# A change to a kernel

A Trainium2 kernel in raw Bass for eight cores. Each change is traced through the code before it is run; then its result is given, and at the end why.

## The inputs

The reference program's inputs, by name, type and shape, before any split over the cores:

~~~text
L0_attn_a_x: float32 [2, 2048, 256]
L0_attn_a_wq: float32 [256, 48]
L0_attn_a_wk: float32 [256, 48]
L0_attn_a_wv: float32 [256, 256]
L0_attn_a_wo: float32 [256, 256]
L0_attn_a_head_dirs: float32 [16, 3]
L0_attn_a_scale: float32 [1]
L0_attn_b_w_qkv: float32 [768, 256]
L0_attn_b_b_qkv: float32 [768]
L0_attn_b_w_out: float32 [256, 256]
L0_attn_b_b_out: float32 [256]
L0_ffn_router_w: float32 [256, 8]
L0_ffn_router_b: float32 [8]
L0_ffn_expert_w: float32 [8, 256, 256]
L0_ffn_expert_b: float32 [8, 256]
~~~

## The kernel

This version passes the check below. Parts that the changes do not touch are left out, as marked.

~~~python
from contextlib import ExitStack
import numpy as np
import concourse.bass as bass
from concourse import mybir
F32 = mybir.dt.float32
BF16 = mybir.dt.bfloat16
ALU = mybir.AluOpType
ACT = mybir.ActivationFunctionType
AX = mybir.AxisListType.X
ds = bass.ds
P = 128
N_CORES = 8
B, T, C, H = 2, 2048, 256, 16
HD = C // H
KC = C // P
NT = T // P
CH = 4
NCH = NT // CH
CW = CH * P
# ... lines 20 to 22 left out
OWN_TILES = OWN // P
CHUNK_STEPS = 3
LN_EPS = 1e-5
MASKED = -1e30
BANK = 512
A_TERMS = [(0, 0), (0, 1), (0, 2), (1, 0), (1, 1), (2, 0)]
A_D = 4
A_ROWS = A_D * len(A_TERMS)
# ... lines 31 to 33 left out
RING1, RING2 = 3, 3
# ... lines 35 to 37 left out
PAIRS = NT // 2
# ... lines 39 to 42 left out
    def __init__(self, eng, sem, base=0):
        self.eng, self.sem, self.base, self.n = eng, sem, base, 0
# ... lines 45 to 48 left out
def hybrid_kernel(nc, io):
    with ExitStack() as whole:
        def sb(name, shape, dt=F32, ctx=whole):
            return ctx.enter_context(nc.sbuf_tensor(name, shape, dt))
        def ps(name, shape, dt=F32, ctx=whole):
            return ctx.enter_context(nc.psum_tensor(name, shape, dt))
        VO = sb("VO", [P, H, NT, HD])
# ... lines 56 to 58 left out
        X = sb("X", [P, NT, C])
        own_out = X[:, CH:CH + OWN_TILES, :]
        parts_a = {s: nc.dram_tensor(f"parts_a_{s}", [H, len(A_TERMS), A_D, T], BF16).ap() for s in "qk"}
        parts_b = {s: nc.dram_tensor(f"parts_b_{s}", [H, 3, HD, T], BF16).ap() for s in "qk"}
# ... lines 63 to 65 left out
        def chunk_stats(link, n, scratch):
# ... lines 67 to 76 left out
            link(nc.vector.tensor_scalar(RS[:, ds(n * CH, CH)], meanvar[:, :, 1], LN_EPS, None, ALU.add))
        def normalise_tile(out, tile):
            return nc.vector.tensor_scalar(out, X[:, ds(tile, 1), :].rearrange("p a n -> p (a n)"),
                                           MEAN[:, ds(tile, 1)], RS[:, ds(tile, 1)], ALU.subtract, ALU.mult)
        def rstd_stage(name):
            with ExitStack() as ctx:
                rooted = ctx.enter_context(nc.semaphore(name + "_rooted"))
                with nc.Block() as block:
                    @block.scalar
                    def _(act):
                        nc.scalar.activation(RS[:], RS[:], ACT.Sqrt).then_inc(rooted, 1)
                    @block.vector
                    def _(dve):
                        dve.wait_ge(rooted, 1)
                        nc.vector.reciprocal(RS[:], RS[:])
        def buffers_a(ctx):
            q1 = [sb(f"aa_q1_{i}", [P, T], BF16, ctx=ctx) for i in range(2)]
            k1 = [sb(f"aa_k1_{i}", [P, T], BF16, ctx=ctx) for i in range(2)]
            q2 = [sb(f"aa_q2_{i}", [P, T], BF16, ctx=ctx) for i in range(2)]
            k2 = [sb(f"aa_k2_{i}", [P, T], BF16, ctx=ctx) for i in range(2)]
            vst = [sb(f"aa_vst{i}", [P, NT, 32], ctx=ctx) for i in range(2)]
            upper = sb("aa_upper", [P, BANK], ctx=ctx)
            identb = sb("aa_identb", [P, P], BF16, ctx=ctx)
            mparts = sb("aa_mparts", [P, P], BF16, ctx=ctx)
# ... lines 101 to 109 stand in the diff
                st = stats_scratch("pa", ctx)
                wqk = sb("pa_wqk", [P, KC, 112], ctx=ctx)
                wv = sb("pa_wv", [P, KC, C], ctx=ctx)
                spread = sb("pa_spread", [112, P], ctx=ctx)
                qscale = sb("pa_qscale", [P, 1], ctx=ctx)
                xn = sb("pa_xn", [P, CH, C], ctx=ctx)
                xnT = [sb(f"pa_xnT{i}", [P, KC, CW], ctx=ctx) for i in range(2)]
# ... lines 117 to 127 stand in the diff
                normed, transposed, xnT_ready = sem("normed"), sem("transposed"), sem("xnT_ready")
                v_ready, v_taken, q_ready, q_taken = sem("v_ready"), sem("v_taken"), sem("q_ready"), sem("q_taken")
                z_ready, z_taken, split, stored = sem("z_ready"), sem("z_taken"), sem("split"), sem("stored")
                cleared = sem("cleared")
                with nc.Block() as block:
                    @block.sync
                    def _(sp):
                        def load_rows(c):
                            sp.dma_start(X[:, c * CH:(c + 1) * CH, :],
                                         io["x"][c * CW:(c + 1) * CW].rearrange("(t p) c -> p t c", p=P)).then_inc(x_in[c], 16)
# ... lines 138 to 146 left out
                        sp.dma_start(own[:], io["own"]).then_inc(later_in, 16)
                        sp.dma_start(wo[:], io["wo"].rearrange("(k p) n -> p k n", p=P)).then_inc(later_in, 16)
                        sp.wait_ge(cleared, 1)
                        sp.dma_start(upper[:, BANK - P:], io["masks"][0]).then_inc(later_in, 16)
                        n_store = 2 * len(A_TERMS)
                        def store(c, which):
# ... lines 153 to 163 stand in the diff
                            store(c, 2)
                        sp.wait_ge(stored, NCH * n_store * 16)
                        sp.wait_ge(later_in, 48)
                    @block.gpsimd
# ... lines 168 to 174 stand in the diff
                        for v in vst:
                            link(nc.gpsimd.memset(v[:], 0.0))
                            nc.gpsimd.memset(v[:, :, HD], 1.0)
                        nc.gpsimd.memset(mparts[:].bitcast(mybir.dt.uint32), 0)
                        nc.gpsimd.memset(zeros[:], 0.0)
                        nc.gpsimd.memset(rsum[:], 0.0)
                        pool.wait_ge(ident_in, 16)
                        nc.gpsimd.tensor_copy(identb[:], identf[:])
                    @block.vector
                    def _(dve):
# ... lines 185 to 187 left out
                        def normalise(n):
                            dve.wait_ge(rooted, n + 1)
                            scales = RS[:, ds(n * CH, CH)]
                            nc.vector.reciprocal(scales, scales).then_inc(scales_ready, 1)
                            dve.wait_ge(scales_ready, n + 1)
# ... lines 193 to 198 stand in the diff
                        for n in range(NCH):
                            if n + 1 < NCH:
# ... lines 201 to 216 stand in the diff
                            act.wait_ge(stat_steps, (n + 1) * CHUNK_STEPS)
                            scales = RS[:, ds(n * CH, CH)]
                            nc.scalar.activation(scales, scales, ACT.Sqrt).then_inc(rooted, 1)
                        def copy_turned(n, par):
                            act.wait_ge(transposed, n + 1)
                            nc.scalar.activation(xnT[par][:], psT[:], ACT.Copy).then_inc(xnT_ready, 1)
# ... lines 223 to 225 left out
                        root(1)
                        for n in range(NCH):
                            if n + 1 < NCH:
# ... lines 229 to 242 stand in the diff
                            pe.wait_ge(xnT_ready, n)
                            for t in range(CH):
                                pe.wait_ge(normed, n * CH + (t + 1))
# ... lines 246 to 251 stand in the diff
                        for n in range(NCH):
                            tokens = xnT[n % 2]
                            pe.wait_ge(xnT_ready, n + 1)
                            pe.wait_ge(q_taken, n)
                            for k in range(KC):
                                last = nc.tensor.matmul(psQ[0:112, :], wqk[:, k, :], tokens[:, k, :], start=(k == 0), stop=(k == KC - 1))
                            last.then_inc(q_ready, 1)
# ... lines 259 to 265 stand in the diff
                                for k in range(KC):
# ... lines 267 to 272 stand in the diff
            m0 = max(0, -(-(first_tile - strip) // CH))
            if m0 >= CH:
                return None
            moving = weights.rearrange("p (m j n) -> p m j n", j=CH, n=P)[:, m0:, strip, :]
# ... lines 277 to 283 stand in the diff
            first_unit = {i: n for n, (i, _, _) in reversed(list(enumerate(units2)))}
            last_unit = {i: n for n, (i, _, _) in enumerate(units2)}
            pt_bufs = 4
# ... lines 287 to 297 stand in the diff
                mrow = sb("aa_mrow", [3 * NT, P], BF16, ctx=ctx)
                u = sb("aa_u", [P, BANK], ctx=ctx)
                ps1 = [ps(f"aa_ps1_{i}", [P, BANK], ctx=ctx) for i in range(RING1)]
                ps2 = [ps(f"aa_ps2_{i}", [P, BANK], ctx=ctx) for i in range(RING2)]
                acc = ps("aa_acc", [P, BANK], ctx=ctx)
                psT = ps("aa_psT", [P, CH, P], ctx=ctx)
                psM = psT[:, 0, :].bitcast(BF16)[:, 0:P]
# ... lines 305 to 311 stand in the diff
                m_turned, m_row, m_in = sem("m_turned"), sem("m_row"), sem("m_in")
                v_copied, acc_copied = sem("v_copied"), sem("acc_copied")
                u_turned, normalised = sem("u_turned"), sem("normalised")
                summed, max_steps = sem("summed"), sem("max_steps")
                max_links, split_links = CH, 5
                def all_steps(eng, step):
                    for head in range(H):
                        step(head, head % 2, head // 2)
                def at_first(s):
                    return s == 0
                def has_head(s, n):
                    return s + n < H
# ... lines 324 to 338 stand in the diff
                        load(2, q1[0], k1[0], 0, in1[0])
                        load_max(0, 0)
                        def step(s, par, half):
                            if has_head(s, 3):
                                sp.wait_ge(ready1, n1 * (s + 2))
                                load(s + 3, q1[1 - par], k1[1 - par], 0, in1[1 - par])
                            if has_head(s, 1):
                                load_max(s + 1, 1 - par)
                            if has_head(s, 2):
                                sp.wait_ge(ready2, n2 * (s + 1))
                                load(s + 2, q2[par], k2[par], SIDE2, in2[par])
                        all_steps(sp, step)
                    @block.vector
                    def _(dve):
                        link = Linked(dve, exchanged)
                        def own_chunk_first(chunk, kept):
# ... lines 355 to 357 left out
                            for c in range(1, NCH):
                                mine = own[:, c:c + 1]
# ... lines 360 to 366 left out
                        def normalise(head):
                            dve.wait_ge(u_turned, head + 1)
                            nc.vector.reciprocal(rsum[:], u_view[:, :, :, HD]).then_inc(summed, 1)
                            dve.wait_ge(summed, head + 1)
                            nc.vector.tensor_tensor(head_out(head), u_view[:, :, :, 0:HD],
# ... lines 372 to 386 stand in the diff
                                steps(nc.vector.tensor_tensor(pmax[:, 0, CH * c:], pmax[:, 0, CH * c:], pmax[:, c, CH * c:], ALU.max))
                            dve.wait_ge(split, head * split_links)
                            steps(nc.vector.tensor_scalar(negmax[:], pmax[:, 0, :], -1.0, None, ALU.mult))
                        for head in range(H):
                            maxima(head)
# ... lines 392 to 396 left out
                        own_chunk_first(out_of(slice(0, H - 1)), kept_out[:, 0:H - 1, :])
                        normalise(H - 1)
                        dve.wait_ge(normalised, H)
                        own_chunk_first(out_of(slice(H - 1, H)), kept_out[:, H - 1:H, :])
                    @block.gpsimd
                    def _(pool):
# ... lines 403 to 409 left out
                        def copy_values(head, par):
                            src = VO[:, ds(head, 1), :, :].rearrange("p a t d -> p (a t) d")
                            nc.gpsimd.tensor_copy(vst[par][:, :, 0:HD], src).then_inc(v_copied, 1)
                        def split_max(head):
                            pool.wait_ge(max_steps, head * max_links + max_links)
                            pool.wait_ge(m_turned, head)
                            high, mid, low = (mparts[:, i * NT:(i + 1) * NT] for i in range(3))
# ... lines 417 to 424 left out
                        def step(s, par, half):
# ... lines 426 to 435 left out
                    def _(act):
                        def copy_acc(head):
                            act.wait_ge(pv_done, head * NT + NT)
                            act.wait_ge(u_turned, head)
                            nc.scalar.activation(u[:], acc[:], ACT.Copy).then_inc(acc_copied, 1)
                        def copy_max_row(head):
                            act.wait_ge(m_turned, head + 1)
                            act.wait_ge(m_in, head * 16)
                            nc.scalar.activation(mrow[:], psM[0:3 * NT, :], ACT.Copy).then_inc(m_row, 1)
                        copy_max_row(0)
                        def step(s, par, half):
                            for n, (i, c0, c1) in enumerate(units2):
# ... lines 448 to 454 left out
                                base = c1 - BANK
                                nc.scalar.activation(pt[i % pt_bufs][:, c0:c1], ps2[(s * n2 + n) % RING2][:, c0 - base:],
                                                     ACT.Exp).then_inc(exped, 1)
                        all_steps(act, step)
                        copy_acc(H - 1)
                    @block.tensor
                    def _(pe):
# ... lines 462 to 468 stand in the diff
                            nc.tensor.matmul(ps1[number % RING1][:, 0:c1 - c0], q1[head % 2][rows, i * P:(i + 1) * P], k1[head % 2][rows, c0:c1],
                                             start=True, stop=True).then_inc(ready1, 1)
                        def scores2(head, par, n, rows):
                            i, c0, c1 = units2[n]
                            number = head * n2 + n
                            if number >= RING2:
                                pe.wait_ge(exped, number - RING2 + 1)
                            nc.tensor.matmul(ps2[number % RING2][:, c0 - (c1 - BANK):], k2[par][rows, i * P:(i + 1) * P], q2[par][rows, c0:c1],
                                             start=True, stop=True).then_inc(ready2, 1)
                        def product(head, par, i):
# ... lines 479 to 484 left out
                            for j in range(CH):
                                mm = times_values(acc, j, vst[par][:, i, :], pt[i % pt_bufs][:], i, (i == 0, i == NT - CH + j))
# ... lines 487 to 492 left out
                                last = nc.tensor.transpose(psT[:, m, :], u[:, m * P:(m + 1) * P], identf[:])
                            last.then_inc(u_turned, 1)
                        def turn_max(head):
# ... lines 496 to 502 stand in the diff
                            scores1(number, whole)
                        def step(s, par, half):
                            pe.wait_ge(in2[par], half * 32 + 32)
                            pe.wait_ge(m_in, s * 16 + 16)
                            n, columns = min(ahead1 + s * n1, H * n1), 0
                            for m, (i, c0, c1) in enumerate(units2):
                                columns += c1 - c0
                                share = min(ahead1 + s * n1 + n1 * columns // sum(b - a for _, a, b in units2), H * n1)
                                scores2(s, par, m, half2 if n < H * n1 else whole)
# ... lines 512 to 536 left out
        def out_project_stage(name, w_name, b_name, load_next, n_chunks, w_early=None):
            with ExitStack() as ctx:
                def sem(n):
                    return ctx.enter_context(nc.semaphore(f"{name}_{n}"))
# ... lines 541 to 551 left out
                with nc.Block() as block:
                    @block.sync
                    def _(sp):
# ... lines 555 to 559 left out
                    if by_head:
                        @block.scalar
                        def _(act):
# ... lines 563 to 570 left out
                    def _(pe):
# ... lines 572 to 599 left out
                    def _(dve):
# ... lines 601 to 606 left out
                        def back(c):
# ... lines 608 to 612 left out
                            nc.vector.tensor_tensor(x_chunk, psY[c % 2][:], x_chunk, ALU.add).then_inc(added, 1)
# ... lines 614 to 622 left out
        def ffn_weights(name, ctx):
# ... lines 624 to 628 left out
            w_in = ctx.enter_context(nc.semaphore(f"{name}_w_in"))
            def load(sp):
                for k in range(KC):
                    sp.dma_start(ew[:, k, :, :], io["expert_w"][:, k * P:(k + 1) * P, :].rearrange("e p d -> p e d")).then_inc(w_in, 16)
                sp.dma_start(eb[:], io["expert_b"]).then_inc(w_in, 16)
                sp.dma_start(rw[:], io["router_w"].rearrange("(k p) n -> p k n", p=P)).then_inc(w_in, 16)
                sp.dma_start(rb[:], io["router_b"]).then_inc(w_in, 16)
                sp.dma_start(countdown[:], io["countdown"]).then_inc(w_in, 16)
            return (ew, eb, rw, rb, countdown, w_in), load
        def ffn_stage(name, weights, n_chunks, stats_after, load_next=None):
            ew, eb, rw, rb, countdown, w_in = weights
            HALF = NE // 2
            with ExitStack() as ctx:
                def sem(n):
                    return ctx.enter_context(nc.semaphore(f"{name}_{n}"))
# ... lines 644 to 671 left out
                with nc.Block() as block:
                    if load_next is not None:
                        @block.sync
                        def _(sp):
                            load_next(sp)
                    @block.scalar
                    def _(act):
                        def copy_turned(n, par):
                            act.wait_ge(turned, n + 1)
                            nc.scalar.activation(xnT[par][:], psT[:], ACT.Copy).then_inc(xnT_ready, 1)
                        def chunk(n, par, more):
# ... lines 683 to 685 left out
                            nc.scalar.activation(gateT[:], psG, ACT.Copy).then_inc(gateT_ready, 1)
# ... lines 687 to 692 left out
                    def _(pe):
# ... lines 694 to 700 left out
                        def expert_unit(n, par, u):
                            t, half = u // 2, u % 2
# ... lines 703 to 736 left out
                    def _(dve):
# ... lines 738 to 742 left out
                        def route(n):
# ... lines 744 to 747 left out
                            nc.vector.tensor_tensor(logit[:], logit[:], over_experts(top[:]), ALU.subtract).then_inc(shifted, 1)
# ... lines 749 to 759 left out
                        def chunk(n, more):
                            route(n)
                            link = Linked(dve, x_steps, n * x_links)
                            for u in range(units):
                                t, half = u // 2, u % 2
# ... lines 765 to 781 left out
        def project_b_weights(ctx):
            w = sb("pb_w", [P, KC, 3 * C], ctx=ctx)
            bias = sb("pb_bias", [P, 3 * C], ctx=ctx)
            w_in = ctx.enter_context(nc.semaphore("pb_w_in"))
            def load(sp):
                sp.dma_start(w[:], io["w_qkv"].rearrange("(k p) n -> p k n", p=P)).then_inc(w_in, 16)
                sp.dma_start(bias[:], io["b_qkv"]).then_inc(w_in, 16)
            return (w, bias, w_in), load
        def buffers_b(ctx):
# ... lines 791 to 795 left out
            vst = sb("ab_vst", [P, NT, 32], ctx=ctx)
            first_in = ctx.enter_context(nc.semaphore("ab_first_in"))
# ... lines 798 to 801 left out
        def load_q_stack(engine, q, head, cols, done):
            row = 0
            for part, terms in Q_RUNS:
                src = parts_b["q"][head:head + 1, part, :, cols].broadcast_to([terms, HD, cols.stop - cols.start])
                engine.dma_start(q[row:row + terms * HD, cols], src).then_inc(done, 16)
                row += terms * HD
        def load_k_stack(engine, k, head, cols, done):
            row = 0
            for terms in K_RUNS:
                src = parts_b["k"][head:head + 1, 0:terms, :, cols].rearrange("a e d t -> (a e d) t")
                engine.dma_start(k[row:row + terms * HD, cols], src).then_inc(done, 16)
                row += terms * HD
        def ffn_and_project_b_stage(ffn, proj, stacks_b):
            q0, k0, two, minus_one, per_right, vst, first_in = stacks_b
            ew, eb, rw, rb, countdown, f_in = ffn
            w, bias, w_in = proj
            PAIRS_E, HB = NE // 2, 2 * C // P
# ... lines 819 to 824 left out
            with ExitStack() as ctx:
                def sem(n):
                    return ctx.enter_context(nc.semaphore(f"fp_{n}"))
# ... lines 828 to 842 left out
                rest = sb("pb_rest", [P, HB, CW], ctx=ctx)
                part = [sb(f"pb_part{i}", [P, HB, CW], BF16, ctx=ctx) for i in range(3)]
# ... lines 845 to 858 left out
                high, mid, low, stored = sem("high"), sem("mid"), sem("low"), sem("stored")
                cleared = sem("cleared")
# ... lines 861 to 876 left out
                with nc.Block() as block:
                    @block.sync
                    def _(sp):
                        for r in range(NCH):
                            if r == NCH - 1:
                                sp.wait_ge(stored, r * n_stores * 16)
                                sp.wait_ge(cleared, 2)
                                most = slice(0, r * CW)
                                load_q_stack(sp, q0, 0, most, first_in)
                                load_k_stack(sp, k0, 0, most, first_in)
                            for i, made in enumerate((high, mid, low)):
                                for blk in range(HB):
                                    sp.wait_ge(made, HB * r + blk + 1)
                                    heads = (blk % 2) * (H // 2)
                                    dst = parts_b["qk"[2 * blk // HB]][heads:heads + H // 2, i, :, ds(r * CW, CW)]
                                    sp.dma_start(dst, part[i][:, blk, :]).then_inc(stored, 16)
                        sp.wait_ge(stored, NCH * n_stores * 16)
                        load_q_stack(sp, q0, 0, slice((NCH - 1) * CW, T), first_in)
                    @block.gpsimd
                    def _(pool):
# ... lines 897 to 901 left out
                        for r in range(NCH):
                            for blk in range(HB):
                                pool.wait_ge(mid, HB * r + blk + 1)
                                pool.wait_ge(stored, r * (n_stores * 16))
                                nc.gpsimd.tensor_tensor(part[2][:, blk, :], rest[:, blk, :], part[1][:, blk, :],
                                                        ALU.subtract).then_inc(low, 1)
                    @block.scalar
                    def _(act):
                        def copy_turned_f(n):
                            act.wait_ge(turnedF, n + 1)
                            nc.scalar.activation(xnTF[n % 2][:], psT[:], ACT.Copy).then_inc(xnTF_ready, 1)
                        def copy_turned_b(m):
                            act.wait_ge(turnedB, m + 1)
                            nc.scalar.activation(xnTB[:], psT[:], ACT.Copy).then_inc(xnTB_ready, 1)
# ... lines 916 to 927 left out
                        def high_part(r, blk):
                            this = r * W_UNITS + R_AT + blk
                            act.wait_ge(w_ready, this + 1)
                            act.wait_ge(stored, r * (n_stores * 16))
                            nc.scalar.activation(part[0][:, blk, :], psW[this % RING_W][:], ACT.Copy).then_inc(high, 1)
                        def mid_part(r, blk):
                            act.wait_ge(w_taken, r * W_UNITS + R_AT + blk + 1)
                            nc.scalar.activation(part[1][:, blk, :], rest[:, blk, :], ACT.Copy).then_inc(mid, 1)
                        copy_turned_f(0)
                        for n in range(NCH + 2):
# ... lines 938 to 959 left out
                            if n < NCH:
                                act.wait_ge(gates_turned, n + 1)
                                nc.scalar.activation(gateT[:], psG, ACT.Copy).then_inc(gateT_ready, 1)
# ... lines 963 to 969 left out
                        act.wait_ge(stored, NCH * n_stores * 16)
                        load_k_stack(act, k0, 0, slice((NCH - 1) * CW, T), first_in)
                    @block.tensor
                    def _(pe):
# ... lines 974 to 1090 left out
                    def _(dve):
# ... lines 1092 to 1104 left out
                        def shift_logits(n):
# ... lines 1106 to 1109 left out
                            nc.vector.tensor_tensor(logit[:], logit[:], over_experts(top[:]), ALU.subtract).then_inc(shifted, 1)
# ... lines 1111 to 1137 left out
                        def take_qk(m, t):
                            this = m * W_UNITS + QK_AT + t
                            dve.wait_ge(w_ready, this + 1)
                            nc.vector.tensor_tensor(qk[m % 2][:, t, :], psW[this % RING_W][:], bias[:, 0:2 * C], ALU.add).then_inc(w_taken, 1)
# ... lines 1142 to 1149 left out
                        def take_rest(r, blk):
                            this = r * W_UNITS + R_AT + blk
                            dve.wait_ge(high, r * HB + blk + 1)
                            if r > 0:
                                dve.wait_ge(low, (r - 1) * HB + blk + 1)
                            nc.vector.tensor_tensor(rest[:, blk, :], psW[this % RING_W][:], part[0][:, blk, :],
                                                    ALU.subtract).then_inc(w_taken, 1)
                        def sum_squares(m):
                            dve.wait_ge(unit_ready, 2 * m)
                            for j, group in enumerate(square_groups(m)):
                                dve.wait_ge(squared, m + j + 1)
                                tiles = square[:, group, :].rearrange("p t (h d) -> p (t h) d", d=HD)
                                nc.vector.tensor_reduce(norm[:, group.start * 2 * H:group.stop * 2 * H], tiles, AX, ALU.add).then_inc(summed, 1)
# ... lines 1163 to 1241 left out
        def attention_b_stage(stacks_b):
# ... lines 1243 to 1246 left out
            q0, k0, two, minus_one, per_right, vst, first_in = stacks_b
# ... lines 1248 to 1257 left out
            with ExitStack() as ctx:
                def sem(name):
                    return ctx.enter_context(nc.semaphore("ab_" + name))
# ... lines 1261 to 1266 left out
                rsum = sb("ab_rsum", [P, OWN_TILES], ctx=ctx)
# ... lines 1268 to 1276 left out
                cleared, stacks_in = sem("cleared"), [first_in, sem("stacks_in1")]
# ... lines 1278 to 1287 left out
                def number(head, kind, n):
# ... lines 1289 to 1298 left out
                with nc.Block() as block:
                    @block.sync
                    def _(sp):
                        def load(head):
                            load_q_stack(sp, qs[head % 2], head, slice(0, T), stacks_in[head % 2])
                            load_k_stack(sp, ks[head % 2], head, slice(0, T), stacks_in[head % 2])
                        sp.wait_ge(cleared, 2)
                        load(1)
                        for h in range(2, H):
                            sp.wait_ge(c_ready, number(h - 1, "cosines", 0))
                            load(h)
                    @block.tensor
                    def _(pe):
                        def unit(head, kind, n):
# ... lines 1313 to 1315 left out
                            for a in range(2):
# ... lines 1317 to 1320 left out
                                cols = ds(q0 + a * BANK, BANK)
# ... lines 1322 to 1378 left out
                    def _(dve):
                        def clip_cosines(head, p):
                            if head > 0:
                                dve.wait_ge(pv_done, (head - 1) * PAIRS + p + 1)
                            for n in range(p * per_pair, (p + 1) * per_pair):
                                dve.wait_ge(c_ready, number(head, "cosines", n) + 1)
# ... lines 1385 to 1387 left out
                        def pair_signs(head, p):
                            dve.wait_ge(c_taken, number(head, "cosines", (p + 1) * per_pair))
                            nc.vector.tensor_scalar(neg[:, 2 * p:2 * p + 2, :], f[:, 2 * p:2 * p + 2, :], 0.0, ONE8,
                                                    ALU.is_lt, ALU.mult).then_inc(neg_ready, 2)
                        def tangents(head, p):
                            dve.wait_ge(rooted, head * PAIRS + p + 1)
                            for n in range(p * per_pair, (p + 1) * per_pair):
                                dve.wait_ge(c_ready, number(head, "numerators", n) + 1)
# ... lines 1396 to 1544 left out
    for half in (0, 64):
# ... lines 1546 to 1552 left out
    row, col = np.indices((P, P))
    upper = np.where(col > row, MASKED, 0.0).astype(f)
# ... lines 1555 to 1568 left out
        own = np.zeros((P, NCH), np.int32)
# ... lines 1570 to 1585 left out
~~~

## The check

Each version is built for the chip and then run in the instruction-level simulator with its race detector on. The run must end, and the outputs must be finite and agree with the reference within bounds. A version can fail by a data race, a semaphore race, a deadlock, NaN or inf, wrong values, a read of memory that it has not written, or a refusal by the build. The simulator fills memory that was never written with NaN and refuses most reads of bytes that still belong to an earlier tile.

## Change 1, to the kernel above

~~~diff
--- before.py
+++ after.py
@@ -101,9 +101,18 @@
             zeros = sb("aa_zeros", [P, NT], ctx=ctx)
             rsum = sb("aa_rsum", [P, CH, CH], ctx=ctx)
             own = sb("aa_own", [P, NCH], mybir.dt.int32, ctx=ctx)
-            return q1, k1, q2, k2, vst, upper, identb, mparts, zeros, rsum, own
+            pmax = sb("aa_pmax", [P, CH, NT], ctx=ctx)
+            ready1, taken1 = ctx.enter_context(nc.semaphore("aa_ready1")), ctx.enter_context(nc.semaphore("aa_taken1"))
+            return q1, k1, q2, k2, vst, upper, identb, mparts, zeros, rsum, own, pmax, ready1, taken1
+        UNITS1 = [(i, c, min(c + BANK, (i + 1) * P)) for i in range(NT) for c in range(0, (i + 1) * P, BANK)]
+        N_EARLY = sum(i < NT - CH for i, _, _ in UNITS1)
+        def row_maximum(scores, i, c0, c1, upper, pmax):
+            most = pmax[:, c0 // BANK, i:i + 1]
+            if c1 == (i + 1) * P:
+                return nc.vector.tensor_tensor_reduce(scores, scores, upper[:, BANK - (c1 - c0):], 1.0, 2 * MASKED, ALU.add, ALU.max, most)
+            return nc.vector.tensor_reduce(most, scores, AX, ALU.max)
         def project_a_stage(buffers, wo):
-            q1, k1, q2, k2, vst, upper, identb, mparts, zeros, rsum, own = buffers
+            q1, k1, q2, k2, vst, upper, identb, mparts, zeros, rsum, own, pmax, ready1, taken1 = buffers
             with ExitStack() as ctx:
                 def sem(name):
                     return ctx.enter_context(nc.semaphore("pa_" + name))
@@ -117,11 +126,14 @@
                 qk3 = sb("pa_qk3", [112, CW], ctx=ctx)
                 z = sb("pa_z", [P, CW], ctx=ctx)
                 rest = sb("pa_rest", [P, CW], ctx=ctx)
-                part = [sb(f"pa_part{i}", [P, CW], BF16, ctx=ctx) for i in range(3)]
+                part = [[sb(f"pa_part{i}_{g}", [P, CW], BF16, ctx=ctx) for i in range(3)] for g in range(2)]
                 psT = ps("pa_psT", [P, KC, CW], ctx=ctx)
                 psV = ps("pa_psV", [P, CH, C], ctx=ctx)
                 psQ = ps("pa_psQ", [P, CW], ctx=ctx)
                 psZ = ps("pa_psZ", [P, CW], ctx=ctx)
+                psS = [ps(f"pa_psS{i}", [P, BANK], ctx=ctx) for i in range(2)]
+                first_in = sem("first_in")
+                rows_of = [[n for n, (i, _, _) in enumerate(UNITS1) if i // CH == c] for c in range(NCH - 1)]
                 x_in = [sem(f"x_in{c}") for c in range(NCH)]
                 ident_in, weights_in, later_in = sem("ident_in"), sem("weights_in"), sem("later_in")
                 stat_steps, rooted, scales_ready = sem("stat_steps"), sem("rooted"), sem("scales_ready")
@@ -153,11 +165,20 @@
                             for s, half in (("q", 0), ("k", 1)):
                                 for j, terms in enumerate(A_TERMS):
                                     if terms[half] == which:
-                                        src = part[which][64 * half:64 * half + 64, :]
+                                        src = part[c % 2][which][64 * half:64 * half + 64, :]
                                         sp.dma_start(parts_a[s][0:H, j, :, ds(c * CW, CW)], src).then_inc(stored, 16)
+                        def load_first_head(c):
+                            cols = ds(c * CW, CW)
+                            for side, dst in (("q", q1[0]), ("k", k1[0])):
+                                src = parts_a[side][0:1, :, :, cols].rearrange("a e r t -> (a e r) t")
+                                sp.dma_start(dst[0:A_ROWS, cols], src).then_inc(first_in, 16)
+                        sp.wait_ge(cleared, 3)
                         for c in range(0, NCH):
                             sp.wait_ge(z_taken, c * 3 + 2)
                             store(c, 0)
+                            if c > 0:
+                                sp.wait_ge(stored, c * n_store * 16)
+                                load_first_head(c - 1)
                             sp.wait_ge(z_taken, c * 3 + 3)
                             store(c, 1)
                             sp.wait_ge(split, c * 3 + 3)
@@ -168,7 +189,9 @@
                     def _(pool):
                         link = Linked(pool, cleared)
                         link(nc.gpsimd.memset(upper[:], 0.0))
-                        for stack in q1 + k1 + q2:
+                        for stack in (q1[0], k1[0]):
+                            link(nc.gpsimd.memset(stack[:].bitcast(mybir.dt.uint32), 0))
+                        for stack in (q1[1], k1[1], q2[0], q2[1]):
                             nc.gpsimd.memset(stack[:].bitcast(mybir.dt.uint32), 0)
                         for stack in k2:
                             nc.gpsimd.memset(stack[:], 1.0)
@@ -193,6 +216,12 @@
                             dve.wait_ge(transposed, n)
                             for t in range(CH):
                                 normalise_tile(xn[:, t, :], n * CH + t).then_inc(normed, 1)
+                        def maxima(c):
+                            dve.wait_ge(later_in, 48)
+                            for n in rows_of[c]:
+                                dve.wait_ge(ready1, n + 1)
+                                i, c0, c1 = UNITS1[n]
+                                row_maximum(psS[n % 2][:, 0:c1 - c0], i, c0, c1, upper, pmax).then_inc(taken1, 1)
                         statistics(0)
                         normalise(0)
                         statistics(1)
@@ -201,16 +230,20 @@
                                 normalise(n + 1)
                             dve.wait_ge(q_ready, n + 1)
                             nc.vector.tensor_copy(qk3[:], psQ[0:112, :]).then_inc(q_taken, 1)
+                            high, mid, low = part[n % 2]
+                            dve.wait_ge(z_taken, n * 3 + 2)
+                            nc.vector.tensor_tensor(rest[:], z[:], high[:], ALU.subtract).then_inc(split, 1)
                             dve.wait_ge(v_ready, n + 1)
                             for t in range(CH):
                                 dst = VO[:, :, n * CH + t, :]
                                 nc.vector.tensor_copy(dst, psV[:, t, :].rearrange("p (h d) -> p h d", h=H)).then_inc(v_taken, 1)
+                            dve.wait_ge(z_taken, n * 3 + 3)
+                            nc.vector.tensor_tensor(low[:], rest[:], mid[:], ALU.subtract).then_inc(split, 2)
                             if n + 2 < NCH:
                                 statistics(n + 2)
-                            dve.wait_ge(z_taken, n * 3 + 2)
-                            nc.vector.tensor_tensor(rest[:], z[:], part[0][:], ALU.subtract).then_inc(split, 1)
-                            dve.wait_ge(z_taken, n * 3 + 3)
-                            nc.vector.tensor_tensor(part[2][:], rest[:], part[1][:], ALU.subtract).then_inc(split, 2)
+                            if n >= 2:
+                                maxima(n - 2)
+                        maxima(NCH - 2)
                     @block.scalar
                     def _(act):
                         def root(n):
@@ -229,14 +262,18 @@
                                 act.wait_ge(v_ready, n)
                                 copy_turned(n + 1, (n + 1) % 2)
                             act.wait_ge(z_ready, n + 1)
-                            act.wait_ge(stored, n * (2 * len(A_TERMS) * 16))
+                            if n >= 1:
+                                act.wait_ge(split, n * 3 - 2)
                             nc.scalar.activation(z[:], psZ[:], ACT.Copy, scale=qscale[:]).then_inc(z_taken, 1)
+                            high, mid, _low = part[n % 2]
                             act.wait_ge(z_taken, n * 3 + 1)
-                            nc.scalar.activation(part[0][:], z[:], ACT.Copy).then_inc(z_taken, 1)
+                            if n >= 2:
+                                act.wait_ge(stored, (n - 1) * (2 * len(A_TERMS) * 16))
+                            nc.scalar.activation(high[:], z[:], ACT.Copy).then_inc(z_taken, 1)
+                            act.wait_ge(split, n * 3 + 1)
+                            nc.scalar.activation(mid[:], rest[:], ACT.Copy).then_inc(z_taken, 1)
                             if n + 2 < NCH:
                                 root(n + 2)
-                            act.wait_ge(split, n * 3 + 1)
-                            nc.scalar.activation(part[1][:], rest[:], ACT.Copy).then_inc(z_taken, 1)
                     @block.tensor
                     def _(pe):
                         def turn(n):
@@ -246,6 +283,14 @@
                                 for k in range(KC):
                                     last = nc.tensor.transpose(psT[:, k, t * P:(t + 1) * P], xn[:, t, k * P:(k + 1) * P], identf[:])
                             last.then_inc(transposed, 1)
+                        def scores(c):
+                            pe.wait_ge(first_in, 32 * (c + 1))
+                            for n in rows_of[c]:
+                                if n >= 2:
+                                    pe.wait_ge(taken1, n - 1)
+                                i, c0, c1 = UNITS1[n]
+                                nc.tensor.matmul(psS[n % 2][:, 0:c1 - c0], q1[0][:, i * P:(i + 1) * P], k1[0][:, c0:c1],
+                                                 start=True, stop=True).then_inc(ready1, 1)
                         pe.wait_ge(ident_in, 16)
                         turn(0)
                         pe.wait_ge(weights_in, 64)
@@ -259,7 +304,8 @@
                             if n + 1 < NCH:
                                 turn(n + 1)
                             pe.wait_ge(q_taken, n + 1)
-                            pe.wait_ge(z_taken, n * 3)
+                            if n >= 1:
+                                pe.wait_ge(z_taken, n * 3 - 2)
                             nc.tensor.matmul(psZ[:], spread[:], qk3[:], start=True, stop=True).then_inc(z_ready, 1)
                             pe.wait_ge(v_taken, n * CH)
                             for t in range(CH):
@@ -267,6 +313,9 @@
                                     last = nc.tensor.matmul(psV[:, t, :], tokens[:, k, t * P:(t + 1) * P], wv[:, k, :],
                                                             start=(k == 0), stop=(k == KC - 1))
                             last.then_inc(v_ready, 1)
+                            if n >= 2:
+                                scores(n - 2)
+                        scores(NCH - 2)
         def head_out(head):
             return VO[:, ds(head, 1), :, :].rearrange("p a (m j) d -> p (a m) j d", j=CH)
         def times_values(acc, strip, values, weights, first_tile, stop):
@@ -277,7 +326,7 @@
             return nc.tensor.matmul(acc[32 * strip:32 * strip + 32, m0 * P:BANK], values, moving,
                                     start=stop[0], stop=stop[1], skip_group_check=True)
         def attention_a_stage(buffers):
-            units1 = [(i, c, min(c + BANK, (i + 1) * P)) for i in range(NT) for c in range(0, (i + 1) * P, BANK)]
+            units1 = UNITS1
             units2 = [(i, max(i * P, c), c + BANK) for i in range(NT) for c in range(0, T, BANK) if c + BANK > i * P]
             n1, n2 = len(units1), len(units2)
             ahead1 = n1 + n1 // 2
@@ -287,11 +336,10 @@
             with ExitStack() as ctx:
                 def sem(name):
                     return ctx.enter_context(nc.semaphore("aa_" + name))
-                q1, k1, q2, k2, vst, upper, identb, mparts, zeros, rsum, own = buffers
+                q1, k1, q2, k2, vst, upper, identb, mparts, zeros, rsum, own, pmax, ready1, taken1 = buffers
                 kept_rows = sb("aa_kept_rows", [P, CH * C], ctx=ctx)
                 kept_out = sb("aa_kept_out", [P, H, CH * HD], ctx=ctx)
                 pt = [sb(f"aa_pt{i}", [P, T], ctx=ctx) for i in range(pt_bufs)]
-                pmax = sb("aa_pmax", [P, CH, NT], ctx=ctx)
                 negmax = sb("aa_negmax", [P, NT], ctx=ctx)
                 mrest = sb("aa_mrest", [P, NT], ctx=ctx)
                 word = sb("aa_word", [P, 1], ctx=ctx)
@@ -305,7 +353,6 @@
                 u_view = psT[:].rearrange("p m (j e) -> p m j e", j=CH)
                 causal, exchanged = sem("causal"), sem("exchanged")
                 in1, in2 = [sem("in1_0"), sem("in1_1")], [sem("in2_0"), sem("in2_1")]
-                ready1, taken1 = sem("ready1"), sem("taken1")
                 ready2, exped = sem("ready2"), sem("exped")
                 pv_done = sem("pv_done")
                 split = sem("split")
@@ -324,15 +371,15 @@
                 with nc.Block() as block:
                     @block.sync
                     def _(sp):
-                        def load(head, q, k, row, done):
+                        def load(head, q, k, row, done, cols=slice(0, T)):
                             for side, dst in (("q", q), ("k", k)):
-                                src = parts_a[side][ds(head, 1)].rearrange("a e r t -> (a e r) t")
-                                sp.dma_start(dst[row:row + A_ROWS, :], src).then_inc(done, 16)
+                                src = parts_a[side][head:head + 1, :, :, cols].rearrange("a e r t -> (a e r) t")
+                                sp.dma_start(dst[row:row + A_ROWS, cols], src).then_inc(done, 16)
                         def load_max(head, par):
                             sp.wait_ge(m_row, head + 1)
                             sp.dma_start(q2[par][SIDE2 + A_ROWS:SIDE2 + A_K, :].rearrange("a (t n) -> a t n", n=P), mrow[:]).then_inc(m_in, 16)
-                        for g in range(2):
-                            load(g, q1[g], k1[g], 0, in1[g])
+                        load(0, q1[0], k1[0], 0, in1[0], slice((NCH - 1) * CW, T))
+                        load(1, q1[1], k1[1], 0, in1[1])
                         for g in range(2):
                             load(g, q2[g], k2[g], SIDE2, in2[g])
                         sp.wait_ge(ready1, n1)
@@ -372,15 +419,11 @@
                                                     rsum[:].unsqueeze(3).broadcast_to([P, CH, CH, HD]),
                                                     ALU.mult).then_inc(normalised, 1)
                         def maxima(head):
-                            for n, (i, c0, c1) in enumerate(units1):
+                            for n in range(N_EARLY if head == 0 else 0, n1):
+                                i, c0, c1 = units1[n]
                                 dve.wait_ge(ready1, head * n1 + (n + 1))
-                                scores, most = ps1[(head * n1 + n) % RING1][:, 0:c1 - c0], pmax[:, c0 // BANK, i:i + 1]
-                                if c1 == (i + 1) * P:
-                                    step = nc.vector.tensor_tensor_reduce(scores, scores, upper[:, BANK - (c1 - c0):],
-                                                                          1.0, 2 * MASKED, ALU.add, ALU.max, most)
-                                else:
-                                    step = nc.vector.tensor_reduce(most, scores, AX, ALU.max)
-                                step.then_inc(taken1, 1)
+                                scores = ps1[(head * n1 + n) % RING1][:, 0:c1 - c0]
+                                row_maximum(scores, i, c0, c1, upper, pmax).then_inc(taken1, 1)
                             dve.wait_ge(taken1, head * n1 + n1)
                             steps = Linked(dve, max_steps, head * max_links)
                             for c in range(1, CH):
@@ -462,7 +505,7 @@
                         def scores1(number, rows):
                             head, n = divmod(number, n1)
                             i, c0, c1 = units1[n]
-                            if n == 0:
+                            if n == 0 or number == N_EARLY:
                                 pe.wait_ge(in1[head % 2], head // 2 * 32 + 32)
                             if number >= RING1:
                                 pe.wait_ge(taken1, number - RING1 + 1)
@@ -496,7 +539,7 @@
                             pe.wait_ge(split, head * split_links + split_links)
                             nc.tensor.transpose(psM, mparts[:], identb[:]).then_inc(m_turned, 1)
                         half1, half2, whole = slice(0, HALF_ROWS), slice(SIDE2, SIDE2 + HALF_ROWS), slice(0, P)
-                        for number in range(n1 + NT // 2):
+                        for number in range(N_EARLY, n1 + NT // 2):
                             scores1(number, whole)
                         turn_max(0)
                         for number in range(n1 + NT // 2, ahead1):
~~~

### Trace

1. Hunks in order.
- Buffers: `pmax`, `ready1`, `taken1` move into `buffers_a`; `UNITS1`, `N_EARLY` and `row_maximum` are new.
- Project stage: `part` becomes two sets of three; `psS` (two banks), `first_in` and `rows_of` are added.
- SP: `store` reads `part[c % 2]`; `load_first_head` is new; a `cleared` wait of 3 and a `stored` wait inside the loop are added.
- Pool: the memsets of `q1[0]` and `k1[0]` are linked on `cleared`.
- DVE: `maxima(c)` is new; the splits move earlier.
- ACT: the `stored` wait moves from `z` to `high` and is one chunk looser; `z` waits on `split`; `mid` precedes `root`.
- PE: `scores(c)` is new; the `z_taken` wait before `psZ` is loosened.
- Attention: unpacks the new names, loads only the last columns of `q1[0]` and `k1[0]` for head 0, starts at `N_EARLY`, and `maxima` skips the early units.

2. Unit numbers. For `i` in 0..3 there is one unit each, 4..7 two, 8..11 three, 12..15 four: n1 = 4 + 8 + 12 + 16 = 40. `N_EARLY` = 24. `rows_of` gives 0..3, 4..11 and 12..23. The early stage thus adds 24 to both `ready1` and `taken1`. Attention starts at number 24, whose wait is `taken1 >= 22`, already met. `maxima(0)` runs 24..39 and waits for values 25..40, and its closing wait is for 40. The counts agree.

3. PSUM space in the project stage: `psT` is 2 x 512 fp32, 2 banks; `psV` is 4 x 256, 2 banks; `psQ` 1; `psZ` 1; `psS` 2. That is 8 banks, exactly the PSUM. It fits. SBUF grows by 3 KiB of `part` plus a moved `pmax`; the total cannot be formed from the printed lines.

4. Are the rows that the early matmul reads written? It reads all 128 partitions of `q1[0]` and `k1[0]`, while the load fills rows 0..23. The rest comes from the memsets. The links raise `cleared` to 1 with `upper`, 2 with `q1[0]` and 3 with `k1[0]`, and SP has `sp.wait_ge(cleared, 3)` before the loop. The chain memset, SP, load, `first_in`, PE covers the rows. For head 0 in attention, units 24..39 need columns up to 2048; 0..1535 are loaded early and 1536..2047 by the new slice, and `number == N_EARLY` waits on `in1[0]`. Units of head 1 start at number 40, where n == 0. Closed.

5. `psS` slots: unit n writes slot n % 2 after `taken1 >= n - 1`, so unit n - 2 is finished. At n = 4, the value 3 means units 0..2 are taken. `row_maximum` takes PSUM `scores` and SBUF `upper`: one PSUM tensor input only, and fp32 output. `later_in >= 48` equals the whole of its three DMAs, so `upper` is complete.

6. Is there a cycle?
- First trip, n = 0: PE issues `psZ` after `q_taken` 1; ACT makes `z` (z_taken 1) and `high` (2); DVE makes `rest` (split 1); ACT makes `mid` (3); DVE makes `low` (split 3).
- Middle trip, n = 2: ACT's `high` waits for `stored` 192, that is chunk 0, which SP issued after split 3. DVE runs `statistics` before any `maxima`, so `root` is fed. PE's `scores(0)` waits for `first_in` 32, which SP issues at c = 1. DVE's `maxima(0)` comes after its own split work, so the ACT chain is not held.
- Last, n = 3: `load_first_head(2)` is issued at c = 3 and `scores(2)` waits for 96.

No cycle appears in the printed lines.

7. Scratch reuse. `z` for n waits for split 3n - 2, which is `rest` of n - 1 completed, so its reader is done; `high` of n - 1 precedes that too, since `rest` waited for it. `psZ` waits for z_taken 3n - 2, the copy of n - 1. `rest` of n + 1 waits for z_taken 3n + 5, beyond `mid` of n at 3n + 3. These hold.

8. What can meet the new `stored` wait? In iteration c, SP runs `store(c, 0)`, then `sp.wait_ge(stored, c * n_store * 16)`, then `load_first_head(c - 1)`. `n_store` is 2 x 6 = 12, so a chunk adds 192. `store(c, 0)` covers the terms (0, 0), (1, 0), (2, 0) for s = "q", and for s = "k" the terms with second index 0, which are also three: 6 DMAs, 96 increments.

At c = 1 the wait is for 192. Issued before it: 192 from chunk 0 and 96 from `store(1, 0)`, in all 288. The value 192 can therefore be reached while up to 96 of chunk 0's increments are missing, for example all of `store(0, 2)`. Does the queue order close that? On the DMA page the Trainium skill states that completion is not FIFO per issuing engine, and that two DMAs in flight sharing a semaphore let the later one's early increments fill the earlier one's count. No line orders `store(1, 0)` after the completion of chunk 0: ACT's `high` at n = 1 has no `stored` wait, since `if n >= 2` guards it. The deleted `act.wait_ge(stored, n * ...)` was what held this apart. So the wait is ambiguous, and the read of `parts_a` behind it is ordered by nothing else.

9. ACT's wait, n = 2: `stored >= 192` guards the reuse of `part[0]`. By then `store(1, 0)`, and after SP passes its own wait also `store(1, 1)` and `store(1, 2)`, may be in flight, up to 384 issued. The same ambiguity stands, with an overwrite of a source still being stored behind it. At n = 3 the wait is 384 with up to 576 issued.

10. `first_in`: `load_first_head(0)` adds 32 at c = 1, `load_first_head(1)` another 32 at c = 2. SP does not wait for the first pair before it issues the second; between them stand only `z_taken`, `split` and `stored`. PE's `first_in >= 32` for `scores(0)` comes at the end of its iteration 2, when 64 may be in flight. A third wait that different increments can meet.

11. Remaining places: the attention semaphores `in1[0]` and `in1[1]` carry one pair each before reuse, and `load(3)` waits for `ready1` 80, past the consumption of head 1's stack. Removing `ready1, taken1 = sem(...)` leaves the handed-over pair in use with its count of 24, as step 2 needs.

12. Weighing. Arithmetic, space and progress agree. The fault met first is SP's wait for `stored` 192 at c = 1 with 288 increments issued, present in the issue order on every run; the DRAM read behind it is the data-race face of the same fault. The wait itself is what a detector of semaphore ordering would name first. The forecast is a semaphore race on `stored`, with `first_in` next.

Verdict before the run: it fails with a semaphore race (chance of passing: 9 in 100).

### Result

The version failed with a semaphore race.

~~~text
SemaphoreRace: SP (I-89) waits for semaphore $124 pa_stored >= 192, which can be met by SP (I-67) (incremented it to 16), SP (I-68) (incremented it to 32), SP (I-69) (incremented it to 48), SP (I-70) (incremented it to 64), SP (I-71) (incremented it to 80), SP (I-72) (incremented it to 96), SP (I-74) (incremented it to 112), SP (I-75) (incremented it to 128), SP (I-76) (incremented it to 144), SP (I-77) (incremented it to 160), SP (I-79) (incremented it to 176), SP (I-80) (incremented it to 192) and also by SP (I-74) (incremented it to 112), SP (I-75) (incremented it to 128), SP (I-76) (incremented it to 144), SP (I-77) (incremented it to 160), SP (I-79) (incremented it to 176), SP (I-80) (incremented it to 192), SP (I-82) (incremented it to 208), SP (I-83) (incremented it to 224), SP (I-84) (incremented it to 240), SP (I-85) (incremented it to 256), SP (I-86) (incremented it to 272), SP
~~~

## Trying a fix

Step 8 found it: SP's I-89 is the wait for `pa_stored >= 192` at c = 1, which I-82 onward, `store(1, 0)`, can help meet. The message is cut at its end. Steps 9 and 10 name the same slip; each chunk needs its own semaphore.

~~~diff
--- before.py
+++ after.py
@@ -133,5 +133,5 @@
                 psZ = ps("pa_psZ", [P, CW], ctx=ctx)
                 psS = [ps(f"pa_psS{i}", [P, BANK], ctx=ctx) for i in range(2)]
-                first_in = sem("first_in")
+                first_in = [sem(f"first_in{c}") for c in range(NCH - 1)]
                 rows_of = [[n for n, (i, _, _) in enumerate(UNITS1) if i // CH == c] for c in range(NCH - 1)]
                 x_in = [sem(f"x_in{c}") for c in range(NCH)]
@@ -140,5 +140,6 @@
                 normed, transposed, xnT_ready = sem("normed"), sem("transposed"), sem("xnT_ready")
                 v_ready, v_taken, q_ready, q_taken = sem("v_ready"), sem("v_taken"), sem("q_ready"), sem("q_taken")
-                z_ready, z_taken, split, stored = sem("z_ready"), sem("z_taken"), sem("split"), sem("stored")
+                z_ready, z_taken, split = sem("z_ready"), sem("z_taken"), sem("split")
+                stored = [sem(f"stored{c}") for c in range(NCH)]
                 cleared = sem("cleared")
                 with nc.Block() as block:
@@ -167,10 +168,10 @@
                                     if terms[half] == which:
                                         src = part[c % 2][which][64 * half:64 * half + 64, :]
-                                        sp.dma_start(parts_a[s][0:H, j, :, ds(c * CW, CW)], src).then_inc(stored, 16)
+                                        sp.dma_start(parts_a[s][0:H, j, :, ds(c * CW, CW)], src).then_inc(stored[c], 16)
                         def load_first_head(c):
                             cols = ds(c * CW, CW)
                             for side, dst in (("q", q1[0]), ("k", k1[0])):
                                 src = parts_a[side][0:1, :, :, cols].rearrange("a e r t -> (a e r) t")
-                                sp.dma_start(dst[0:A_ROWS, cols], src).then_inc(first_in, 16)
+                                sp.dma_start(dst[0:A_ROWS, cols], src).then_inc(first_in[c], 16)
                         sp.wait_ge(cleared, 3)
                         for c in range(0, NCH):
@@ -178,5 +179,5 @@
                             store(c, 0)
                             if c > 0:
-                                sp.wait_ge(stored, c * n_store * 16)
+                                sp.wait_ge(stored[c - 1], n_store * 16)
                                 load_first_head(c - 1)
                             sp.wait_ge(z_taken, c * 3 + 3)
@@ -184,5 +185,5 @@
                             sp.wait_ge(split, c * 3 + 3)
                             store(c, 2)
-                        sp.wait_ge(stored, NCH * n_store * 16)
+                        sp.wait_ge(stored[NCH - 1], n_store * 16)
                         sp.wait_ge(later_in, 48)
                     @block.gpsimd
@@ -269,5 +270,5 @@
                             act.wait_ge(z_taken, n * 3 + 1)
                             if n >= 2:
-                                act.wait_ge(stored, (n - 1) * (2 * len(A_TERMS) * 16))
+                                act.wait_ge(stored[n - 2], 2 * len(A_TERMS) * 16)
                             nc.scalar.activation(high[:], z[:], ACT.Copy).then_inc(z_taken, 1)
                             act.wait_ge(split, n * 3 + 1)
@@ -285,5 +286,5 @@
                             last.then_inc(transposed, 1)
                         def scores(c):
-                            pe.wait_ge(first_in, 32 * (c + 1))
+                            pe.wait_ge(first_in[c], 32)
                             for n in rows_of[c]:
                                 if n >= 2:
~~~

Each `stored[c]` gains exactly 192 and each `first_in[c]` exactly 32, so every wait asks for the whole of its semaphore and nothing later can meet it. SP's waits for chunks 0 to 2 inside the loop and for chunk 3 at the end cover all stores. Five more semaphores are taken. The remaining risks are a left-out line that uses `stored` and a fault in the handover to attention that the race hid; both look small. Chance of passing: 85 in 100.

The patched version passed the check.

The run confirms the cause and the patch, in the simulator; the patched version was not run on a chip. The patch cures the fault on `stored` and `first_in` and gives up no overlap that the change opened. No run tested the `first_in` hunks alone. "each chunk needs its own semaphore" is too strong: for `stored`, two semaphores alternating by chunk would do, since each is waited for before its next chunk is stored.

## Why change 1 failed

The deciding rule is on the Trainium skill's DMA page: DMAs in flight that share a semaphore can fill each other's count, and completion is not FIFO per issuing engine.

In the passing kernel `act.wait_ge(stored, n * (2 * len(A_TERMS) * 16))` stood before `z`. At n = 1 it held back the `z_taken` value that `store(1, 0)` needs, so nothing beyond 192 had been issued. A chip could be harmed too: `load_first_head` could read `parts_a` before chunk 0 has landed (not run).

The trace in hindsight. The forecast was right, and step 8 decided it.

Step 8 has a false detail: "the terms (0, 0), (1, 0), (2, 0) for s = "q"". With `terms[half] == which` and half 0, q takes (0, 0), (0, 1), (0, 2); k takes (0, 0), (1, 0), (2, 0). The count of 6 DMAs holds. Step 6's "stored 192, that is chunk 0" is also false, since 384 may be issued by then; step 9 corrects it.

Step 4 relied on `Linked`, whose body is left out. Steps 9 and 10 named further ambiguous waits on `stored` and `first_in`; the printed part of the message shows neither, and the patched version has neither, using `stored[n - 2]` and `first_in[c]`. Its pass supports steps 2, 3 and 11, and step 6's finding of no cycle, in the simulator.

To carry over. When a change loosens a wait that kept batches of DMAs apart, recount for each wait on their shared semaphore how many increments may have been issued by then; if that exceeds the value waited for, the wait names its batch only where the surplus increments are ordered after the wait, or after the increments that it counted.
